# A change to a kernel

A Trainium2 kernel in raw Bass. Each change is traced through the code before it is run; then its result is given, and at the end why.

## The inputs

From the reference program:

~~~python
kernel_name = 'mk_recurrent_d2_jaxref_r4_da5a5f'
~~~

The reference program's inputs, by name, type and shape:

~~~text
L0_attn_x: float32 [8, 512, 256]
L0_attn_Wq: float32 [256, 1024]
L0_attn_Wk: float32 [256, 1024]
L0_attn_Wv: float32 [256, 1024]
L0_attn_Wo: float32 [1024, 256]
L0_attn_bo: float32 [256]
L0_ffn_w_gate: int32 [768, 256]
L0_ffn_w_up: int32 [768, 256]
L0_ffn_w_down: int32 [256, 768]
L1_attn_wq: float32 [256, 256]
L1_attn_bq: float32 [256]
L1_attn_wk: float32 [256, 256]
L1_attn_bk_: float32 [256]
L1_attn_wv: float32 [256, 256]
L1_attn_bv: float32 [256]
L1_attn_wo: float32 [256, 256]
L1_attn_bo: float32 [256]
L1_ffn_w1: float32 [8, 256, 704]
L1_ffn_w3: float32 [8, 256, 704]
L1_ffn_w2: float32 [8, 704, 256]
~~~

## The kernel

This version passes the check below. Parts that the changes do not touch are left out, as marked.

~~~python
from contextlib import ExitStack
import numpy as np
import concourse.bass as bass
from concourse import mybir
from concourse.alu_op_type import AluOpType as ALU
ACT = mybir.ActivationFunctionType
AXX = mybir.AxisListType.X
F32 = mybir.dt.float32
F32R = mybir.dt.float32r
BF16 = mybir.dt.bfloat16
I32 = mybir.dt.int32
P = 128
B, T, C = 8, 512, 256
NT = T // P
NC = C // P
# ... lines 16 to 22 left out
H1, D1 = 16, 16
NG1 = 4
# ... lines 25 to 29 left out
S3 = 3 * D1
# ... lines 31 to 44 left out
    def sb(self, name, shape, dt=F32):
        return self.ctx.enter_context(self.nc.sbuf_tensor(name, shape, dt))
    def ps(self, name, shape, dt=F32):
        return self.ctx.enter_context(self.nc.psum_tensor(name, shape, dt))
    def sem(self, name):
        return self.ctx.enter_context(self.nc.semaphore(name))
def setup_constants(nc, m, c):
    c.ident = m.sb("ident", [P, P])
# ... lines 53 to 69 left out
    c.wq_hi = m.sb("wq_hi", [P, NC, NP0 * PC0], F32R)
    c.wq_lo = m.sb("wq_lo", [P, NC, NP0 * PC0], F32R)
# ... lines 72 to 78 left out
    c.rope = m.sb("rope", [P, NT, 3, D0 // 2])
    c.bo = m.sb("bo", [P, C])
# ... lines 81 to 168 left out
def layer0(nc, m, c, io):
    with ExitStack() as ctx:
        t = Mem(nc, ctx)
        x = t.sb("x", [P, 2 * NT, C])
        xn = t.sb("xn", [P, NT, C])
# ... lines 174 to 182 left out
        qs = t.sb("qs", [P, 2, T], F32R)
# ... lines 184 to 211 left out
        proj_done = t.sem("proj_done")
# ... lines 213 to 232 left out
        so_done = t.sem("so_done")
        mul_done = t.sem("mul_done")
        stats1_done = t.sem("stats1_done")
        SLOT = (3, 0, 3, 0)
        FOUR = (3, 0, 1, 2)
        HALF = (slice(0, D0), slice(D0, 2 * D0))
# ... lines 239 to 242 left out
        with nc.Block() as block:
# ... lines 244 to 305 left out
                def project(hp, i, bank):
                    cols = bass.ds(hp * PC0, PC0)
                    for k in range(NC):
                        xh, xl = (a[:, k, i * P:(i + 1) * P] for a in (xt_hi, xt_lo))
                        pe.matmul(w[:, bank, 0:PC0], xh, c.wq_hi[:, k, cols], start=(k == 0), stop=False)
                        pe.matmul(w[:, bank, 0:PC0], xh, c.wq_lo[:, k, cols], start=False, stop=False)
                        mm = pe.matmul(w[:, bank, 0:PC0], xl, c.wq_hi[:, k, cols], start=False, stop=(k == NC - 1))
                    mm.then_inc(proj_done, 1)
# ... lines 314 to 415 left out
                def out_project(i, pairs):
                    for k in pairs:
                        oh, ol = (a[:, k, i * P:(i + 1) * P] for a in (ho_hi, ho_lo))
                        pe.matmul(w[:, FOUR[i], 0:C], oh, c.wo_hi[:, k, :], start=(k == 0), stop=False)
                        pe.matmul(w[:, FOUR[i], 0:C], oh, c.wo_lo[:, k, :], start=False, stop=False)
                        mm = pe.matmul(w[:, FOUR[i], 0:C], ol, c.wo_hi[:, k, :], start=False, stop=(k == NP0 - 1))
                    if NP0 - 1 in pairs:
                        mm.then_inc(wo_done, 1)
# ... lines 424 to 483 left out
                def take_v(n, hp, i, bank):
                    act.wait_ge(proj_done, NT * n + i + 1)
                    act.copy(v_ring[:, hp % 4 * NT + i, :], w[:, bank, 4 * D0:PC0]).then_inc(v_done, 1)
# ... lines 487 to 675 left out
            def _(pool):
# ... lines 677 to 720 left out
                pool.sem_inc(av_done, 1)
                pool.sem_inc(o_lo_done, 1)
                for i in range(NT):
# ... lines 724 to 729 stand in the diff
        r1, r3 = (t.sb(f"raw{n}", [P, NC, width]) for n, width in ((1, FP1), (3, FM1)))
        r2 = t.sb("raw2", [P, NF1, C])
        w1h, w1l = ((first, t.sb(n, [P, NC, FP1], F32R)) for first, n in ((c.w1h0, "w1h1"), (c.w1l0, "w1l1")))
# ... lines 733 to 735 left out
        sg_hid = t.sb("sg_hid", [P, 2, 2, T])
        sg, hid = sg_hid[:, 0], sg_hid[:, 1]
        SPLIT = 3
# ... lines 739 to 745 stand in the diff
        shift = t.sb("shift1", [P, B * NT])
# ... lines 747 to 777 left out
        a_bias_in = t.sem("a_bias_in")
# ... lines 779 to 787 stand in the diff
            return slice(FR1, P) if f == NF1 - 1 else slice(0, P)
        with nc.Block() as block:
            @block.sync
            def _(sp):
# ... lines 792 to 811 left out
                def store(e):
                    for i in range(NT):
                        sp.wait_ge(g_done, NT * e + i + 1)
                        dst = io.gate1.rearrange("b (e k) c -> e b k c", e=E1)[bass.ds(e, 1), 2 * i:2 * i + 2]
                        sp.dma_start(dst.rearrange("o b k c -> (o b) k c"), go[:, i, :]).then_inc(g_stored, 16)
                for b in range(B):
                    sp.dma_start(xa[b], io.x1[b].rearrange("(t p) c -> p t c", p=P)).then_inc(x_in[b], 16)
                    if b == B // 2 - 1:
# ... lines 820 to 826 stand in the diff
                sp.wait_ge(xt_lo_done, NC * B)
                sp.dma_start(io.xt1_lo, c.xt1_lo[:].bitcast(F32)).then_inc(xt_stored, 16)
# ... lines 829 to 833 left out
                sp.dma_start(r1[:], io.wqkv1.rearrange("(c p) n -> p c n", p=P)).then_inc(a_w_in, 16)
                sp.wait_ge(hi2, E1)
                sp.wait_ge(lo2, E1)
# ... lines 837 to 842 stand in the diff
                pool.memset(c.sel[2 * S3:P], 0.0).then_inc(sel_set, 1)
                pool.wait_ge(sel_set, 1)
                for row in (0, 2):
                    for e in range(2):
# ... lines 847 to 858 stand in the diff
                        pool.tensor_tensor(hl[:, f, :], hid[:, f % 2, :], hh[:, f, :].bitcast(F32),
                                           ALU.subtract).then_inc(hid_lo_done, 1)
            @block.scalar
            def _(act):
# ... lines 863 to 910 left out
                for b in range(B):
# ... lines 912 to 920 left out
                    if b == SPLIT:
                        act.wait_ge(w13_in, 48)
                        act.copy(w1h[0][:], r1[:]).then_inc(hi13, 1)
                        act.copy(w3h[0][:], r3[:]).then_inc(hi13, 1)
                turned_hi(B - 1)
                act.wait_ge(w2_in, 48)
# ... lines 927 to 932 stand in the diff
                    if part < 2:
                        dve.wait_ge(hi13, 2 * e + part + 1)
                        hi, lo, raw = ((w1h, w1l, r1), (w3h, w3l, r3))[part]
                        dve.tensor_tensor(lo[u][:], raw[:], hi[u][:].bitcast(F32), ALU.subtract).then_inc(lo13, 1)
                    else:
                        dve.wait_ge(hi2, e + 1)
                        dve.tensor_tensor(w2l[u][:], r2[:], w2h[u][:].bitcast(F32), ALU.subtract).then_inc(lo2, 1)
                def split_attention(part):
                    dve.wait_ge(a_hi_done, part + 1)
# ... lines 942 to 949 stand in the diff
                        dve.tensor_tensor(c.w2l0[:, 0:NC, :], r2[:, 0:NC, :], c.w2h0[:, 0:NC, :].bitcast(F32), ALU.subtract).then_inc(a_lo_done, 1)
# ... lines 951 to 996 left out
                turned_lo(B - 1)
# ... lines 998 to 1009 stand in the diff
                    return xt[:, k, :].rearrange("p (b e k) -> p b e k", b=B, e=E1)[:, :, bass.ds(e, 1), :].rearrange("p b o k -> p b (o k)")
                def ffn(e, u):
                    pe.wait_ge(hi13, 2 * e + 2)
                    pe.wait_ge(lo13, 2 * e + 2)
                    for f in range(NF1):
                        cols = slice(f * P, (f + 1) * P)
# ... lines 1016 to 1047 left out
                for b in range(B):
# ... lines 1049 to 1052 left out
                    for k in range(NC):
                        for i in range(NT):
                            mm = pe.transpose(dn[:, b % 2 * NC + k, i * P:(i + 1) * P], xn[:, b % 2, i, k * P:(k + 1) * P], c.ident[:])
# ... lines 1056 to 1090 stand in the diff
        pt = t.sb("pt1", [P, 2, HG, NT, T])
        nm = t.sb("nm", [P, 2, NT, HG])
        sn = t.sb("sn", [P, NT, 4, 2 * D1], F32R)
# ... lines 1094 to 1096 left out
        ot_hi, ot_lo = (t.sb(n, [P, NC, T], F32R) for n in ("ot_hi", "ot_lo"))
# ... lines 1098 to 1101 left out
        pn = t.ps("pn", [P, 512])
        w = t.ps("w1a", [P, 2, 512])
        sn_hi_done = t.sem("a_sn_hi_done")
        xs_in = t.sem("a_xs_in")
        xg_in = t.sem("a_xg_in")
        x_stored = t.sem("a_x_stored")
        x_done = t.sem("a_x_done")
# ... lines 1109 to 1125 stand in the diff
        av_done = t.sem("a_av_done")
# ... lines 1127 to 1131 left out
        ot_hi_done = t.sem("a_ot_hi_done")
        ot_lo_done = t.sem("a_ot_lo_done")
# ... lines 1134 to 1142 stand in the diff
                def load_xs(b):
                    sp.dma_start(xs_hi[:].bitcast(F32), io.xt1_hi[:, :, bass.ds(b * T, T)]).then_inc(xs_in, 16)
                    sp.dma_start(xs_lo[:].bitcast(F32), io.xt1_lo[:, :, bass.ds(b * T, T)]).then_inc(xs_in, 16)
                def load_xg(b):
                    for dst, src in ((x1, io.x1), (g1, io.gate1)):
                        sp.dma_start(dst[:], src[bass.ds(b, 1)].rearrange("o (t p) c -> p (o t) c", p=P)).then_inc(xg_in, 16)
                def store(b):
# ... lines 1150 to 1185 stand in the diff
                        if i == 0:
                            pool.wait_ge(xg_in, 32 * b + 32)
# ... lines 1188 to 1238 stand in the diff
                              start=True, stop=True).then_inc(st_done, 1)
# ... lines 1240 to 1249 left out
                def turn_n(q):
                    pe.wait_ge(sn_done, q + 1)
                    if not isinstance(q, int) or q > 3:
                        pe.wait_ge(on_done, q - 2)
                    for i in range(NT):
                        mm = pe.transpose(pn[:, i * P:(i + 1) * P], sn[:, i].rearrange("p a b -> p (a b)").bitcast(F32), c.ident[:])
# ... lines 1256 to 1274 stand in the diff
                        oh, ol = (a[:, k, i * P:(i + 1) * P] for a in (ot_hi, ot_lo))
                        pe.matmul(w[:, i % 2, 0:C], oh, wo_hi[:, k, :], start=(k == 0), stop=False)
                        pe.matmul(w[:, i % 2, 0:C], oh, wo_lo[:, k, :], start=False, stop=False)
                        mm = pe.matmul(w[:, i % 2, 0:C], ol, wo_hi[:, k, :], start=False, stop=(k == NC - 1))
                    mm.then_inc(out_done, 1)
                def group(b, g, first=False, last=False):
# ... lines 1281 to 1287 stand in the diff
                                score(q + 1, (g + 1) % NG1, h + 1, i)
# ... lines 1289 to 1333 stand in the diff
                    for g in range(NG1):
                        group(b, g, first=b == 0, last=b == B - 1)
                q = NG1 * B - 1
# ... lines 1337 to 1346 left out
            def _(dve):
# ... lines 1348 to 1352 left out
                def split_n(q, g):
# ... lines 1354 to 1357 left out
                    dve.wait_ge(sn_hi_done, q + 1)
# ... lines 1359 to 1366 stand in the diff
                    dve.reciprocal(inv[:], v[:, :, :, D1:D1 + 1]).then_inc(inv_done, 1)
# ... lines 1368 to 1382 stand in the diff
                    dve.tensor_tensor(so[:, i % 2, :], w[:, i % 2, 0:C], bo[:], ALU.add).then_inc(so_done, 1)
                def group(b, g, first=False, last=False):
# ... lines 1385 to 1391 stand in the diff
                        for i in range(NT):
                            if h < HG - 1 and more1:
# ... lines 1394 to 1421 stand in the diff
                take_n(0, 0)
                for b in range(B):
                    for g in range(NG1):
# ... lines 1425 to 1431 stand in the diff
            def _(act):
# ... lines 1433 to 1494 stand in the diff
                for q in (NG1 * B - 2, NG1 * B - 1):
# ... lines 1496 to 1498 left out
def program(nc, io):
    with ExitStack() as ctx:
# ... lines 1501 to 1503 left out
        with ExitStack() as inner:
            m0 = Mem(nc, inner)
            load_layer0(nc, m0, c, io)
# ... lines 1507 to 1518 stand in the diff
            experts(nc, c, io)
        attention1(nc, c, io)
def kernel(**inputs):
# ... lines 1522 to 1527 left out
    arrays = {
# ... lines 1529 to 1532 left out
        "wg0": a["L0_ffn_w_gate"].T,
        "wu0": a["L0_ffn_w_up"].T,
        "wd0": a["L0_ffn_w_down"].T,
        "rope": rope_tables(),
        "wqkv1": np.concatenate([a["L1_attn_wq"].T, a["L1_attn_wk"].T, a["L1_attn_wv"].T], 1),
        "bqkv1": np.concatenate([a["L1_attn_bq"], a["L1_attn_bk_"], a["L1_attn_bv"]]),
        "wo1": a["L1_attn_wo"].T,
        "bo1": a["L1_attn_bo"],
        "w1": a["L1_ffn_w1"],
        "w3": a["L1_ffn_w3"],
        "w2": a["L1_ffn_w2"],
    }
    nc = bacc.Bacc("TRN2", target_bir_lowering=False, num_devices=1)
    io = Names()
    arrays = {"in_" + k: np.ascontiguousarray(v) for k, v in arrays.items()}
    aps = {k: nc.dram_tensor(k, v.shape, mybir.dt.from_np(v.dtype), kind="ExternalInput").ap() for k, v in arrays.items()}
    (io.x, io.wqkv0, io.wo0, io.bo0, io.wg0, io.wu0, io.wd0, io.rope, io.wqkv1, io.bqkv1, io.wo1, io.bo1,
     io.w1, io.w3, io.w2) = aps.values()
    io.x1 = nc.dram_tensor("x1_scratch", (B, T, C), F32, kind="Internal").ap()
# ... lines 1552 to 1557 stand in the diff
    return r.results[0]["out_dram"]
~~~

## The check

Each version is built for the chip and then run in the instruction-level simulator with its race detector on. The run must end, and the outputs must be finite and agree with the reference within bounds. A version can fail by a data race, a semaphore race, a deadlock, NaN or inf, wrong values, a read of memory that it has not written, or a refusal by the build. The simulator fills memory that was never written with NaN and refuses most reads of bytes that still belong to an earlier tile.

## Change 1, to the kernel above

~~~diff
--- before.py
+++ after.py
@@ -724,6 +724,29 @@
                     rotate(0, i)
                 for b in range(B):
                     row(b, last=b == B - 1)
+def project_z(pe, c, n, s, out, xs):
+    cols = slice(s * C + n % 2 * P, s * C + n % 2 * P + P)
+    for k in range(NC):
+        pe.matmul(out, c.w1h0[:, k, cols], xs[0][:, k, :], start=(k == 0), stop=False)
+        pe.matmul(out, c.w1h0[:, k, cols], xs[1][:, k, :], start=False, stop=False)
+        mm = pe.matmul(out, c.w1l0[:, k, cols], xs[0][:, k, :], start=False, stop=(k == NC - 1))
+    mm.then_inc(c.z_done, 1)
+def round_z(act, c, n, s, src):
+    act.wait_ge(c.z_done, 2 * n + s + 1)
+    if n > 0:
+        act.wait_ge(c.z_stored, 96 * n)
+    act.activation(c.zt[:, 0, s, :], src, ACT.Identity, bias=c.bz[:, 2 * s + n % 2:2 * s + n % 2 + 1], scale=1.0).then_inc(c.zt_hi_done, 1)
+def rest_z(dve, c, n, s, src):
+    dve.wait_ge(c.zt_hi_done, 2 * n + s + 1)
+    dve.scalar_tensor_tensor(out=c.zt[:, 1, s, :], in0=src, scalar=c.bz[:, 2 * s + n % 2:2 * s + n % 2 + 1],
+                             in1=c.zt[:, 0, s, :].bitcast(F32), op0=ALU.add, op1=ALU.subtract).then_inc(c.zt_lo_done, 1)
+def store_z(sp, c, io, n):
+    for s, parts in enumerate(((0, 1, 0), (0, 0, 1))):
+        sp.wait_ge(c.zt_hi_done, 2 * n + s + 1)
+        sp.wait_ge(c.zt_lo_done, 2 * n + s + 1)
+        for r, part in enumerate(parts):
+            dst = io.z1[n % 2, s].rearrange("h (r d) t -> h r d t", d=D1)[:, r]
+            sp.dma_start(dst, c.zt[:, part, s, :].bitcast(F32)).then_inc(c.z_stored, 16)
 def experts(nc, c, io):
     with ExitStack() as ctx:
         t = Mem(nc, ctx)
@@ -739,7 +762,7 @@
         rows = [h[:].bitcast(F32).rearrange("p f t -> p (f t)")[:, r * NT * C:(r + 1) * NT * C] for h in (hh, hl) for r in range(3)]
         rows += [sg_hid[:, r].rearrange("p s t -> p (s t)") for r in range(2)]
         xa = [r.rearrange("p (t c) -> p t c", c=C) for r in rows]
-        xn = c.qn[:].rearrange("p t n -> p (t n)")[:, 0:2 * NT * C].rearrange("p (r t n) -> p r t n", r=2, t=NT)
+        xn = c.zt[:].bitcast(F32).rearrange("p l w n -> p (l w n)").rearrange("p (r t n) -> p r t n", r=2, t=NT)
         aggr = t.sb("aggr1", [P, B * NT, 2])
         dev = t.sb("dev1", [P, B * NT])
         rstd = t.sb("rstd1", [P, B * NT])
@@ -779,9 +802,6 @@
         a_bias_done = t.sem("a_bias_done")
         a_hi_done = t.sem("a_hi_done")
         a_lo_done = t.sem("a_lo_done")
-        a_proj_done = t.sem("a0_proj_done")
-        a_qn_done = t.sem("a0_qn_done")
-        own_set = t.sem("own_set")
         sel_set = t.sem("sel_set")
         GU1 = 2 * NF1 - 1
         def rows_of(f):
@@ -820,7 +840,8 @@
                         load13(0)
                 load2(0)
                 load(1)
-                sp.dma_start(c.bqkv1[:], io.bqkv1.partition_broadcast(P)).then_inc(a_bias_in, 16)
+                sp.dma_start(c.bz[:], io.bqkv1[0:2 * C].rearrange("(j p) -> p j", p=P)).then_inc(a_bias_in, 16)
+                sp.dma_start(c.bv1[:], io.bqkv1[2 * C:3 * C].partition_broadcast(P)).then_inc(a_bias_in, 16)
                 sp.dma_start(c.bo1[:], io.bo1.partition_broadcast(P)).then_inc(a_bias_in, 16)
                 sp.wait_ge(xt_hi_done, NC * B)
                 sp.dma_start(io.xt1_hi, c.xt1_hi[:].bitcast(F32)).then_inc(xt_stored, 16)
@@ -837,6 +858,7 @@
                 sp.dma_start(r2[:, 0:NC, :], io.wo1.rearrange("(c p) n -> p c n", p=P)).then_inc(a_w_in, 16)
                 store(E1 - 2)
                 store(E1 - 1)
+                store_z(sp, c, io, 0)
                 sp.wait_ge(xt_stored, 32)
             @block.gpsimd
             def _(pool):
@@ -847,12 +869,6 @@
                         pool.affine_select(out=c.sel[2 * S3:P, e, :], in_=c.sel[2 * S3:P, e, :], compare_op=ALU.not_equal, fill=1.0,
                                            base=-(row + e), pattern=[[0, T]], channel_multiplier=1).then_inc(sel_set, 1)
                     pool.wait_ge(sel_set, 3 + row)
-                pool.memset(c.own[:], 1.0).then_inc(own_set, 1)
-                pool.wait_ge(own_set, 1)
-                for e, (base, sign) in enumerate(((S3 - 1, -1), (-S3, 1))):
-                    pool.affine_select(out=c.own[:, e:e + 1], in_=c.own[:, e:e + 1], compare_op=ALU.is_ge, fill=0.0,
-                                       base=base, pattern=[[0, 1]], channel_multiplier=sign).then_inc(own_set, 1)
-                pool.wait_ge(own_set, 3)
                 for e in range(E1):
                     for f in range(NF1 - 1):
                         pool.wait_ge(hid_hi_done, NF1 * e + f + 1)
@@ -927,6 +943,9 @@
                 act.copy(w2h[0][:], r2[:]).then_inc(hi2, 1)
                 for e in range(E1):
                     ffn(e, e % 2, last=e == E1 - 1)
+                act.wait_ge(a_bias_done, 1)
+                for s in range(2):
+                    round_z(act, c, 0, s, w[:, s, :])
             @block.vector
             def _(dve):
                 def split(e, u, part):
@@ -942,8 +961,8 @@
                     if part == 0:
                         dve.scalar_tensor_tensor(out=c.w1l0[:, :, 0:C], in0=r1[:, :, 0:C], scalar=0.25,
                                                  in1=c.w1h0[:, :, 0:C].bitcast(F32), op0=ALU.mult, op1=ALU.subtract).then_inc(a_lo_done, 1)
-                        dve.wait_ge(a_bias_in, 32)
-                        dve.tensor_scalar(c.bqkv1[:, 0:C], c.bqkv1[:, 0:C], 0.25, None, ALU.mult).then_inc(a_bias_done, 1)
+                        dve.wait_ge(a_bias_in, 48)
+                        dve.tensor_scalar(c.bz[:, 0:2], c.bz[:, 0:2], 0.25, None, ALU.mult).then_inc(a_bias_done, 1)
                     elif part == 1:
                         dve.tensor_tensor(c.w1l0[:, :, C:], r1[:, :, C:], c.w1h0[:, :, C:].bitcast(F32), ALU.subtract).then_inc(a_lo_done, 1)
                     else:
@@ -998,12 +1017,8 @@
                 split(0, 0, 2)
                 for e in range(E1):
                     ffn(e, e % 2, last=e == E1 - 1)
-                dve.wait_ge(a_bias_done, 1)
-                for i in range(NT):
-                    for j, (at, width) in enumerate(((0, 2 * C), (2 * C, C))):
-                        dve.wait_ge(a_proj_done, 2 * i + j + 1)
-                        dve.tensor_tensor(c.qn[:, i, at:at + width], w[:, (2 * i + j) % 4, 0:width], c.bqkv1[:, at:at + width],
-                                          ALU.add).then_inc(a_qn_done, 1)
+                for s in range(2):
+                    rest_z(dve, c, 0, s, w[:, s, :])
             @block.tensor
             def _(pe):
                 def tokens(xt, k, e):
@@ -1056,35 +1071,22 @@
                         mm.then_inc(xn_turned, 1)
                 pe.wait_ge(xt_hi_done, NC * B)
                 pe.wait_ge(xt_lo_done, NC * B)
-                def project0(i):
-                    for j, (at, width) in enumerate(((0, 2 * C), (2 * C, C))):
-                        if i > 1:
-                            pe.wait_ge(a_qn_done, 2 * i + j - 3)
-                        out = w[:, (2 * i + j) % 4, 0:width]
-                        for k in range(NC):
-                            xh, xl = (a[:, k, i * P:(i + 1) * P] for a in (c.xt1_hi, c.xt1_lo))
-                            cols = slice(at, at + width)
-                            pe.matmul(out, xh, c.w1h0[:, k, cols], start=(k == 0), stop=False)
-                            pe.matmul(out, xh, c.w1l0[:, k, cols], start=False, stop=False)
-                            mm = pe.matmul(out, xl, c.w1h0[:, k, cols], start=False, stop=(k == NC - 1))
-                        mm.then_inc(a_proj_done, 1)
                 for e in range(E1):
                     ffn(e, e % 2)
                 pe.wait_ge(a_hi_done, 2)
                 pe.wait_ge(a_lo_done, 2)
-                for i in range(NT):
-                    project0(i)
+                for s in range(2):
+                    project_z(pe, c, 0, s, w[:, s, :], (c.xt1_hi[:, :, 0:T], c.xt1_lo[:, :, 0:T]))
 def attention1(nc, c, io):
     HG = H1 // NG1
     with ExitStack() as ctx:
         t = Mem(nc, ctx)
         wq_hi, wq_lo, wo_hi, wo_lo = c.w1h0, c.w1l0, c.w2h0, c.w2l0
-        qn, bqkv, bo, own, sel = c.qn, c.bqkv1, c.bo1, c.own, c.sel
+        bv, bo, sel = c.bv1, c.bo1, c.sel
         xs_hi, xs_lo = (t.sb(n, [P, NC, T], F32R) for n in ("xs_hi", "xs_lo"))
         x1 = t.sb("x1_sb", [P, NT, C])
         g1 = t.sb("g1_sb", [P, NT, C])
-        zq = t.sb("zq1", [P, NT, HG, 3, D1], F32R)
-        zk = t.sb("zk1", [P, NT, HG, 3, D1], F32R)
+        vn = t.sb("vn", [P, NT, C])
         qb = t.sb("qb", [P, NG1, 2, T], F32R)
         kb = t.sb("kb", [P, NG1, HG, T], F32R)
         vs = t.sb("vs", [P, NT, H1, 2 * D1])
@@ -1109,17 +1111,17 @@
         zs_set = t.sem("a_zs_set")
         sel_copied = t.sem("a_sel_copied")
         vs_set = t.sem("a_vs_set")
-        proj_done = t.sem("a_proj_done")
-        qn_done = t.sem("a_qn_done")
-        z_hi_done = t.sem("a_z_hi_done")
-        z_lo_done = t.sem("a_z_lo_done")
-        z_turned = t.sem("a_z_turned")
-        stack_done = t.sem("a_stack_done")
+        kz_dve = t.sem("a_kz_dve")
+        kz_pool = t.sem("a_kz_pool")
+        vp_done = t.sem("a_vp_done")
+        vn_done = t.sem("a_vn_done")
+        stack_in = t.sem("a_stack_in")
         s_done = t.sem("a_s_done")
         max_done = t.sem("a_max_done")
         sn_done = t.sem("a_sn_done")
         n_turned = t.sem("a_n_turned")
-        n_done = t.sem("a_n_done")
+        n_dve = t.sem("a_n_dve")
+        n_act = t.sem("a_n_act")
         st_done = t.sem("a_st_done")
         exp_done = t.sem("a_exp_done")
         vs_done = t.sem("a_vs_done")
@@ -1134,9 +1136,9 @@
         out_done = t.sem("a_out_done")
         so_done = t.sem("a_so_done")
         mul_done = t.sem("a_mul_done")
-        TURNS = ((0, 0), (0, 1), (0, 3), (1, 1))
-        STACKS = ((0, 0), (0, 1), (0, 3), (1, 0), (1, 1), (1, 2))
-        PROJECTIONS = ((1, 3), (2, 0), (2, 2), (2, 3))
+        Z_PE, Z_ACT, Z_DVE = ((0, 2), (2, 0)), ((0, 3), (2, 1)), ((1, 1), (2, 2))
+        V_PE, V_DVE = ((1, 0), (1, 3), (2, 1), (2, 3)), ((1, 1), (2, 0), (2, 2), (3, 0))
+        O_PE, O_DVE = ((0, 2), (1, 1), (2, 0), (2, 3)), ((0, 3), (1, 2), (2, 1), (3, 0))
         with nc.Block() as block:
             @block.sync
             def _(sp):
@@ -1150,36 +1152,57 @@
                     sp.wait_ge(x_done, NT * b + NT + 2)
                     sp.dma_start(io.out[bass.ds(b, 1)].rearrange("o (t p) c -> p (o t) c", p=P), x1[:]).then_inc(x_stored, 16)
                     sp.wait_ge(x_stored, 16 * b + 16)
-                load_xs(1)
+                def load_stacks(q):
+                    n, g = q // 2, q % NG1
+                    sp.wait_ge(c.z_stored, 96 * n + 96)
+                    if q < NG1:
+                        sp.wait_ge(kz_pool, g + 1)
+                    else:
+                        sp.wait_ge(st_done, 16 * (q - NG1) + 16)
+                    zq, zk = (io.z1[n % 2, s, g % 2 * HG:(g % 2 + 1) * HG].rearrange("(a e) r t -> e r a t", e=2) for s in range(2))
+                    for e in range(2):
+                        rows = slice(e * S3, (e + 1) * S3)
+                        sp.dma_start(qb[rows, g].bitcast(F32), zq[e]).then_inc(stack_in, 16)
+                        sp.dma_start(kb[rows, g].rearrange("p (a e) t -> p e a t", e=2)[:, e].bitcast(F32), zk[e]).then_inc(stack_in, 16)
+                def store_half(b, u):
+                    if b > 0:
+                        sp.wait_ge(stack_in, 64 * (NG1 * (b - 1) + 2 * u + 2))
+                    store_z(sp, c, io, 2 * b + u)
+                sp.wait_ge(kz_dve, 1)
+                load_stacks(0)
+                load_xs(0)
+                load_stacks(1)
                 sp.wait_ge(c.g_stored, 16 * NT * E1)
                 load_xg(0)
-                for b in range(B - 2):
-                    sp.wait_ge(proj_done, 2 * NT * b + 4 * NT)
-                    load_xs(b + 2)
-                    store(b)
-                    load_xg(b + 1)
-                store(B - 2)
-                load_xg(B - 1)
+                store_half(0, 1)
+                load_stacks(2)
+                load_stacks(3)
+                sp.wait_ge(vp_done, NT)
+                load_xs(1)
+                for b in range(B):
+                    if b < B - 1:
+                        store_half(b + 1, 0)
+                        load_stacks(NG1 * (b + 1))
+                        load_stacks(NG1 * (b + 1) + 1)
+                        store_half(b + 1, 1)
+                        load_stacks(NG1 * (b + 1) + 2)
+                        if b < B - 2:
+                            load_xs(b + 2)
+                        load_stacks(NG1 * (b + 1) + 3)
+                    if b > 0:
+                        store(b - 1)
+                        load_xg(b)
                 store(B - 1)
             @block.gpsimd
             def _(pool):
                 pool.sem_inc(x_done, 2)
-                pool.sem_inc(proj_done, 2 * NT)
-                pool.sem_inc(qn_done, 2 * NT)
+                pool.memset(kb[0:2 * S3, 0, HG // 2:HG].bitcast(F32), 0.0).then_inc(kz_pool, 1)
+                for g in range(1, NG1):
+                    pool.memset(kb[0:2 * S3, g].bitcast(F32), 0.0).then_inc(kz_pool, 1)
                 pool.memset(sn[:].bitcast(F32), 0.0).then_inc(zs_set, 1)
                 pool.memset(vs[:], 0.0).then_inc(vs_set, 1)
                 pool.wait_ge(vs_set, 1)
                 pool.memset(vs[:, :, :, D1:D1 + 1], 1.0).then_inc(vs_set, 1)
-                def split_z(b, g):
-                    q = NG1 * b + g
-                    src = qn[:, :, g * HG * D1:(g + 1) * HG * D1]
-                    pool.wait_ge(z_hi_done, 4 * q + 2)
-                    pool.tensor_tensor(zq[:, :, :, 1, :], src.rearrange("p t (h d) -> p t h d", d=D1),
-                                       zq[:, :, :, 0, :].bitcast(F32), ALU.subtract).then_inc(z_lo_done, 1)
-                    pool.wait_ge(z_hi_done, 4 * q + 4)
-                    ks = qn[:, :, C + g * HG * D1:C + (g + 1) * HG * D1]
-                    pool.tensor_tensor(zk[:, :, :, 2, :], ks.rearrange("p t (h d) -> p t h d", d=D1),
-                                       zk[:, :, :, 0, :].bitcast(F32), ALU.subtract).then_inc(z_lo_done, 1)
                 def finish(b):
                     for i in range(NT):
                         pool.wait_ge(so_done, NT * b + i + 1)
@@ -1188,51 +1211,49 @@
                         pool.tensor_tensor(so[:, i % 2, :], so[:, i % 2, :], g1[:, i, :], ALU.mult).then_inc(mul_done, 1)
                         pool.wait_ge(mul_done, NT * b + i + 1)
                         pool.tensor_tensor(x1[:, i, :], x1[:, i, :], so[:, i % 2, :], ALU.add).then_inc(x_done, 1)
-                def row(b, first=False, last=False):
-                    for g in range(NG1):
-                        if not (last and g > 0):
-                            split_z(b + (g + 3) // NG1, (g + 3) % NG1)
-                        if g == 2 and not first:
-                            finish(b - 1)
-                for g in range(3):
-                    split_z(0, g)
                 for b in range(B):
-                    row(b, first=b == 0, last=b == B - 1)
-                finish(B - 1)
+                    finish(b)
             @block.tensor
             def _(pe):
-                def project(b, i):
-                    for j, (at, width) in enumerate(((0, 2 * C), (2 * C, C))):
-                        if i > 0:
-                            pe.wait_ge(qn_done, 2 * NT * b + 2 * i - 1 + j)
-                        else:
-                            pe.wait_ge(stack_done, 6 * (NG1 * b - 1) + 4 + 2 * j)
-                        for k in range(NC):
-                            xh, xl = (a[:, k, i * P:(i + 1) * P] for a in (xs_hi, xs_lo))
-                            cols = slice(at, at + width)
-                            pe.matmul(w[:, j, 0:width], xh, wq_hi[:, k, cols], start=(k == 0), stop=False)
-                            pe.matmul(w[:, j, 0:width], xh, wq_lo[:, k, cols], start=False, stop=False)
-                            mm = pe.matmul(w[:, j, 0:width], xl, wq_hi[:, k, cols], start=False, stop=(k == NC - 1))
-                        mm.then_inc(proj_done, 1)
-                def turn_z(q, j, bank_read):
-                    if j == 0:
-                        pe.wait_ge(z_hi_done, 4 * q + 4)
-                        pe.wait_ge(z_lo_done, 2 * q + 2)
-                    pe.wait_ge(bank_read[0], bank_read[1])
-                    for i in range(NT):
-                        src = (zq, zk)[j // 2][:, i, j % 2 * 2:j % 2 * 2 + 2].rearrange("p h s d -> p (h s d)")
-                        mm = pe.transpose(w[0:2 * S3, j % 2, i * P:(i + 1) * P], src.bitcast(F32), c.ident[:])
-                    mm.then_inc(z_turned, 1)
+                def project_half(b, u, s):
+                    bank = w[:, s, :]
+                    if s == 0:
+                        pe.wait_ge(xs_in, 32 * b + 32)
+                    if b == 0:
+                        pe.wait_ge(vn_done, NT // 2 + s + 1)
+                    elif u == 1 and b == 1:
+                        pe.wait_ge(vn_done, NT * b + NT // 2 + s + 1)
+                    elif u == 1:
+                        pe.wait_ge(ot_lo_done, NC * (b - 2) + s + 1)
+                    elif b < 3:
+                        pe.wait_ge(c.zt_lo_done, 2 * (2 * b - 1) + s + 1)
+                    else:
+                        pe.wait_ge(so_done, NT * (b - 3) + NT // 2 + s + 1)
+                    project_z(pe, c, 2 * b + u, s, bank, (xs_hi, xs_lo))
+                def project_v(b, i):
+                    if i > 1:
+                        pe.wait_ge(vn_done, NT * b + i - 1)
+                    elif b > 0:
+                        pe.wait_ge(c.zt_lo_done, 4 * b + i + 1)
+                    else:
+                        pe.wait_ge(xs_in, 32)
+                    for k in range(NC):
+                        xh, xl = (a[:, k, i * P:(i + 1) * P] for a in (xs_hi, xs_lo))
+                        pe.matmul(w[:, i % 2, 0:C], xh, wq_hi[:, k, 2 * C:], start=(k == 0), stop=False)
+                        pe.matmul(w[:, i % 2, 0:C], xh, wq_lo[:, k, 2 * C:], start=False, stop=False)
+                        mm = pe.matmul(w[:, i % 2, 0:C], xl, wq_hi[:, k, 2 * C:], start=False, stop=(k == NC - 1))
+                    mm.then_inc(vp_done, 1)
                 def score(q, g, h, i):
-                    if h < 2 and i == 0:
-                        pe.wait_ge(stack_done, 6 * q + (3 if h == 0 else 6))
+                    if h == 0 and i == 0:
+                        pe.wait_ge(stack_in, 64 * q + 64)
                     n = 16 * q + 4 * h + i
                     pe.wait_ge(max_done, n)
                     pe.matmul(ps[:, i % 2, :], qb[0:2 * S3, g, h // 2, i * P:(i + 1) * P], kb[0:2 * S3, g, h, :],
                               start=True, stop=True).then_inc(s_done, 1)
                 def score_t(q, g, h, i):
                     if h == 0 and i == 0:
-                        pe.wait_ge(n_done, 2 * q + 2)
+                        pe.wait_ge(n_dve, q + 1)
+                        pe.wait_ge(n_act, q + 1)
                     n = 16 * q + 4 * h + i
                     pe.wait_ge(exp_done, n)
                     pe.matmul(pst[:, i % 2, :], kb[:, g, h, i * P:(i + 1) * P], qb[:, g, h // 2, :],
@@ -1256,19 +1277,26 @@
                     mm.then_inc(n_turned, 1)
                 def turn_o(q, n_turns):
                     pe.wait_ge(ou_done, q + 1)
-                    pe.wait_ge(n_done, 2 * n_turns)
+                    pe.wait_ge(n_dve, n_turns)
+                    pe.wait_ge(n_act, n_turns)
                     for i in range(NT):
                         mm = pe.transpose(pn[:, i * P:(i + 1) * P], ou[:, i * P:(i + 1) * P], c.ident[:])
                     mm.then_inc(o_turned, 1)
                 def turn_on(b, k):
                     if k == 0:
                         pe.wait_ge(on_done, NG1 * b + NG1)
+                    if b < B - 2:
+                        pe.wait_ge(vn_done, NT * (b + 2) + NT // 2 + k + 1)
+                    else:
+                        pe.wait_ge(so_done, NT * (b - 1) + NT // 2 + k + 1)
                     for i in range(NT):
                         mm = pe.transpose(w[:, k, i * P:(i + 1) * P], on[:, i, k * P:(k + 1) * P], c.ident[:])
                     mm.then_inc(on_turned, 1)
                 def out_project(b, i):
                     if i < 2:
                         pe.wait_ge(ot_lo_done, NC * b + NC)
+                        if b < B - 2:
+                            pe.wait_ge(c.zt_lo_done, 4 * (b + 2) + 2 + i + 1)
                     else:
                         pe.wait_ge(so_done, NT * b + i - 1)
                     for k in range(NC):
@@ -1281,7 +1309,6 @@
                     q = NG1 * b + g
                     more1, more2 = (not (last and g + n >= NG1) for n in (1, 2))
                     back1, back2 = (not (first and g < n) for n in (1, 2))
-                    projects = g == 1 and not last
                     for h in range(HG):
                         for i in range(NT):
                             if h < HG - 1 and more1:
@@ -1289,45 +1316,27 @@
                             elif h == HG - 1 and more2:
                                 score(q + 2, (g + 2) % NG1, 0, i)
                             score_t(q, g, h, i)
-                            if (h, i) in TURNS and more2:
-                                j = TURNS.index((h, i))
-                                if j < 2 and g == 2 and not first:
-                                    bank_read = (ot_lo_done, NC * b)
-                                elif j < 2 and g == 3 and not first:
-                                    bank_read = (so_done, NT * b)
-                                else:
-                                    bank_read = (stack_done, 6 * (q + 2) + (-2, 0, 1, 2)[j])
-                                turn_z(q + 2, j, bank_read)
-                            if (h, i) in PROJECTIONS and projects:
-                                if (h, i) == PROJECTIONS[0]:
-                                    pe.wait_ge(xs_in, 32 * b + 32)
-                                    pe.wait_ge(z_lo_done, 2 * q + 6)
-                                project(b + 1, PROJECTIONS.index((h, i)))
+                            if g % 2 == 0 and (h, i) in Z_PE and not last:
+                                project_half(b + 1, g // 2, Z_PE.index((h, i)))
+                            if g == 1 and (h, i) in V_PE and not last:
+                                project_v(b + 1, V_PE.index((h, i)))
+                            if g == 3 and (h, i) in O_PE and not first:
+                                out_project(b - 1, O_PE.index((h, i)))
                             if h == 1 and i == 2 and back2:
                                 turn_o(q - 2, q + 1)
-                            if h == HG - 1:
-                                if i == 1 and more1:
-                                    turn_n(q + 1)
-                                if g == 1 and not first and i >= 2:
-                                    if last:
-                                        pe.wait_ge(stack_done, 6 * (q + 2) + 3 + i)
-                                    else:
-                                        pe.wait_ge(qn_done, 2 * NT * (b + 1) + 5 + i)
-                                    turn_on(b - 1, i - 2)
-                                if g == 2 and not first:
-                                    if i < 2 and not last:
-                                        pe.wait_ge(stack_done, 6 * (q + 2) + 5 + i)
-                                    out_project(b - 1, i)
+                            if h == HG - 1 and i == 1 and more1:
+                                turn_n(q + 1)
+                            if h == HG - 1 and g == 1 and not first and i >= 2:
+                                turn_on(b - 1, i - 2)
                         if back1:
                             weigh(q - 1, (g + 3) % NG1, h, b + 1 if g else b)
-                for j in range(4):
-                    turn_z(0, j, (qn_done, 2 * NT) if j < 2 else (stack_done, j - 1))
                 for n in range(HG + 1):
                     for i in range(NT):
                         score(n // HG, n // HG, n % HG, i)
-                        if n < 2 and i % 2:
-                            j = 2 * n + i // 2
-                            turn_z(1, j, (stack_done, 6 + (-2, 0, 1, 2)[j]))
+                        if n == 1:
+                            project_v(0, i)
+                        if n == 2 and i % 2:
+                            project_half(0, 1, i // 2)
                 pe.wait_ge(sel_copied, NG1)
                 turn_n(0)
                 for b in range(B):
@@ -1359,8 +1368,7 @@
                     dve.tensor_tensor(sn[:, :, 0:2, 2:4], v, sn[:, :, 0:2, 0:2].bitcast(F32), ALU.subtract).then_inc(sn_done, 1)
                 def take_n(q, g):
                     dve.wait_ge(n_turned, q + 1)
-                    for a in range(2):
-                        dve.tensor_copy(qb[2 * S3:P, g, a, :], pn[2 * D1 * a:2 * D1 * (a + 1), :]).then_inc(n_done, 1)
+                    dve.tensor_copy(qb[2 * S3:P, g, 0, :], pn[0:2 * D1, :]).then_inc(n_dve, 1)
                 def take_o(q, g):
                     dve.wait_ge(o_turned, q + 1)
                     v = pn[:].rearrange("p (t h d) -> p t h d", t=NT, h=HG)
@@ -1368,15 +1376,14 @@
                     dve.wait_ge(inv_done, q + 1)
                     dve.tensor_tensor(on[:, :, g * HG * D1:(g + 1) * HG * D1].rearrange("p t (h d) -> p t h d", h=HG),
                                       v[:, :, :, 0:D1], inv[:].to_broadcast([P, NT, HG, D1]), ALU.mult).then_inc(on_done, 1)
-                def take_proj(b, i):
-                    for j, (at, width) in enumerate(((0, 2 * C), (2 * C, C))):
-                        dve.wait_ge(proj_done, 2 * NT * b + 2 * i + j + 1)
-                        dve.tensor_tensor(qn[:, i, at:at + width], w[:, j, 0:width], bqkv[:, at:at + width],
-                                          ALU.add).then_inc(qn_done, 1)
-                def split_ot(b):
-                    for k in range(NC):
-                        dve.wait_ge(ot_hi_done, NC * b + k + 1)
-                        dve.tensor_tensor(ot_lo[:, k, :], w[:, k, :], ot_hi[:, k, :].bitcast(F32), ALU.subtract).then_inc(ot_lo_done, 1)
+                def take_v(b, i):
+                    dve.wait_ge(vp_done, NT * b + i + 1)
+                    if b > 0:
+                        dve.wait_ge(vs_done, b)
+                    dve.tensor_tensor(vn[:, i, :], w[:, i % 2, 0:C], bv[:], ALU.add).then_inc(vn_done, 1)
+                def split_ot(b, k):
+                    dve.wait_ge(ot_hi_done, NC * b + k + 1)
+                    dve.tensor_tensor(ot_lo[:, k, :], w[:, k, :], ot_hi[:, k, :].bitcast(F32), ALU.subtract).then_inc(ot_lo_done, 1)
                 def take_out(b, i):
                     dve.wait_ge(out_done, NT * b + i + 1)
                     dve.wait_ge(x_done, NT * b + i + 1)
@@ -1385,7 +1392,6 @@
                     q = NG1 * b + g
                     more1, more2 = (not (last and g + n >= NG1) for n in (1, 2))
                     back2 = not (first and g < 2)
-                    projects = g == 1 and not last
                     for h in range(HG):
                         if h == HG - 1 and more1:
                             split_n(q + 1, g + 1)
@@ -1394,28 +1400,29 @@
                                 maximum(q + 1, g + 1, h + 1, i)
                             elif h == HG - 1 and more2:
                                 maximum(q + 2, g, 0, i)
-                            if (h, i) in PROJECTIONS and projects:
-                                if (h, i) == PROJECTIONS[0]:
-                                    dve.wait_ge(vs_done, b + 1)
-                                    dve.wait_ge(z_lo_done, 2 * q + 6)
-                                take_proj(b + 1, PROJECTIONS.index((h, i)))
+                            if g == 2 and h == 0 and i < NC and not first:
+                                split_ot(b - 1, i)
+                            if g % 2 == 0 and (h, i) in Z_DVE and not last:
+                                s = Z_DVE.index((h, i))
+                                rest_z(dve, c, 2 * (b + 1) + g // 2, s, w[:, s, :])
+                            if g == 1 and (h, i) in V_DVE and not last:
+                                take_v(b + 1, V_DVE.index((h, i)))
+                            if g == 3 and (h, i) in O_DVE and not first:
+                                take_out(b - 1, O_DVE.index((h, i)))
                             if h == 1 and i == 3 and back2:
                                 take_o(q - 2, (g + 2) % NG1)
-                            if h == HG - 1:
-                                if i == 1 and more1:
-                                    take_n(q + 1, (g + 1) % NG1)
-                                if g == 1 and not first and i == 3:
-                                    split_ot(b - 1)
-                                if g == 2 and not first:
-                                    take_out(b - 1, i)
+                            if h == HG - 1 and i == 1 and more1:
+                                take_n(q + 1, (g + 1) % NG1)
+                dve.memset(kb[0:2 * S3, 0, 0:HG // 2].bitcast(F32), 0.0).then_inc(kz_dve, 1)
                 dve.memset(inv[:], 0.0).then_inc(max_done, 1)
-                for g in range(NG1):
-                    dve.tensor_copy(kb[2 * S3:P, g].rearrange("p (a e) t -> p a e t", e=2),
-                                    sel[2 * S3:P].unsqueeze(1).to_broadcast([P - 2 * S3, 2, 2, T])).then_inc(sel_copied, 1)
                 dve.wait_ge(zs_set, 1)
                 for h in range(HG):
                     for i in range(NT):
                         maximum(0, 0, h, i)
+                        if h == 1:
+                            take_v(0, i)
+                        if h == 3 and i < 2:
+                            rest_z(dve, c, 1, i, w[:, i, :])
                 split_n(0, 0)
                 for i in range(NT):
                     maximum(1, 1, 0, i)
@@ -1425,7 +1432,8 @@
                         group(b, g, first=b == 0, last=b == B - 1)
                 for q in (NG1 * B - 2, NG1 * B - 1):
                     take_o(q, q % NG1)
-                split_ot(B - 1)
+                for k in range(NC):
+                    split_ot(B - 1, k)
                 for i in range(NT):
                     take_out(B - 1, i)
             @block.scalar
@@ -1433,62 +1441,51 @@
                 def exps(q, g, h, i):
                     act.wait_ge(st_done, 16 * q + 4 * h + i + 1)
                     act.activation(pt[:, g % 2, h, i, :], pst[:, i % 2, :], ACT.Exp).then_inc(exp_done, 1)
-                def split_z(b, g):
-                    q = NG1 * b + g
-                    if g == 0:
-                        act.wait_ge(qn_done, 2 * NT * b + 2 * NT)
-                    act.wait_ge(z_turned, 4 * q)
-                    qs = qn[:, :, g * HG * D1:(g + 1) * HG * D1].rearrange("p t (h d) -> p t h d", d=D1)
-                    for j in (0, 2):
-                        act.copy(zq[:, :, :, j, :], qs).then_inc(z_hi_done, 1)
-                    ks = qn[:, :, C + g * HG * D1:C + (g + 1) * HG * D1].rearrange("p t (h d) -> p t h d", d=D1)
-                    for j in (0, 1):
-                        act.copy(zk[:, :, :, j, :], ks).then_inc(z_hi_done, 1)
-                def take_stack(q, g, j):
-                    rows = slice(0, 2 * S3)
-                    if j < 2:
-                        act.wait_ge(z_turned, 4 * q + j + 1)
-                        act.copy(qb[rows, g, j, :], w[rows, j, :]).then_inc(stack_done, 1)
-                    else:
-                        h = j - 2
-                        act.wait_ge(z_turned, 4 * q + 3 + h // 2)
-                        act.mul(kb[rows, g, h, :], w[rows, h // 2, :], own[rows, h % 2:h % 2 + 1]).then_inc(stack_done, 1)
+                def take_n(q, g):
+                    act.wait_ge(n_turned, q + 1)
+                    act.copy(qb[2 * S3:P, g, 1, :], pn[2 * D1:4 * D1, :]).then_inc(n_act, 1)
                 def take_o(q):
                     act.wait_ge(av_done, q + 1)
                     act.wait_ge(o_turned, q)
                     act.copy(ou[:], po[:]).then_inc(ou_done, 1)
                 def pass_v(b):
-                    act.wait_ge(qn_done, 2 * NT * b + 2 * NT)
+                    act.wait_ge(vn_done, NT * b + NT)
                     act.wait_ge(av_done, NG1 * b)
-                    act.copy(vs[:, :, :, 0:D1], qn[:, :, 2 * C:].rearrange("p t (h d) -> p t h d", d=D1)).then_inc(vs_done, 1)
+                    act.copy(vs[:, :, :, 0:D1], vn[:].rearrange("p t (h d) -> p t h d", d=D1)).then_inc(vs_done, 1)
                 def turn_on(b, k):
                     act.wait_ge(on_turned, NC * b + k + 1)
                     act.copy(ot_hi[:, k, :], w[:, k, :]).then_inc(ot_hi_done, 1)
                 def group(b, g, first=False, last=False):
                     q = NG1 * b + g
-                    more2, more3 = (not (last and g + n >= NG1) for n in (2, 3))
+                    more1 = not (last and g + 1 >= NG1)
                     back2 = not (first and g < 2)
                     for h in range(HG):
                         if h == 0 and g == 1 and not first:
                             pass_v(b)
-                        if h == HG - 1 and more3:
-                            split_z(b + (g + 3) // NG1, (g + 3) % NG1)
                         for i in range(NT):
                             exps(q, g, h, i)
                             if h == 0 and i == 0 and back2:
                                 take_o(q - 2)
-                            if (h, i) in STACKS and more2:
-                                take_stack(q + 2, (g + 2) % NG1, STACKS.index((h, i)))
+                            if g % 2 == 0 and (h, i) in Z_ACT and not last:
+                                s = Z_ACT.index((h, i))
+                                round_z(act, c, 2 * (b + 1) + g // 2, s, w[:, s, :])
+                            if h == HG - 1 and i == 1 and more1:
+                                take_n(q + 1, (g + 1) % NG1)
                             if h == HG - 1 and g == 1 and not first and i >= 2:
                                 turn_on(b - 1, i - 2)
+                def pick(g):
+                    act.copy(kb[2 * S3:P, g].rearrange("p (a e) t -> p a e t", e=2),
+                             sel[2 * S3:P].unsqueeze(1).to_broadcast([P - 2 * S3, 2, 2, T])).then_inc(sel_copied, 1)
+                pick(0)
+                pick(1)
                 act.wait_ge(vs_set, 2)
+                pass_v(0)
+                for s in range(2):
+                    round_z(act, c, 1, s, w[:, s, :])
+                pick(2)
+                pick(3)
                 act.copy(ou[:, 0:1], c.ident[:, 0:1]).then_inc(exp_done, 1)
-                for g in range(2):
-                    split_z(0, g)
-                    for j in range(6):
-                        take_stack(g, g, j)
-                split_z(0, 2)
-                pass_v(0)
+                take_n(0, 0)
                 for b in range(B):
                     for g in range(NG1):
                         group(b, g, first=b == 0, last=b == B - 1)
@@ -1507,12 +1504,16 @@
             layer0(nc, m0, c, io)
         c.w1h0, c.w1l0 = (m.sb(n, [P, NC, FP1], F32R) for n in ("w1h0", "w1l0"))
         c.w2h0, c.w2l0 = (m.sb(n, [P, NF1, C], F32R) for n in ("w2h0", "w2l0"))
-        c.qn = m.sb("qn", [P, NT, 3 * C])
-        c.bqkv1 = m.sb("bqkv1", [P, 3 * C])
+        c.zt = m.sb("zt", [P, 2, 2, T], F32R)
+        c.bz = m.sb("bz", [P, 4])
+        c.bv1 = m.sb("bv1", [P, C])
         c.bo1 = m.sb("bo1_sb", [P, C])
-        c.own = m.sb("own", [P, 2])
         c.sel = m.sb("sel", [P, 2, T])
         c.g_stored = m.sem("g_stored")
+        c.z_done = m.sem("z_done")
+        c.zt_hi_done = m.sem("zt_hi_done")
+        c.zt_lo_done = m.sem("zt_lo_done")
+        c.z_stored = m.sem("z_stored")
         with ExitStack() as inner:
             m1 = Mem(nc, inner)
             c.xt1_hi, c.xt1_lo = (m1.sb(n, [P, NC, B * T], F32R) for n in ("xt1_hi", "xt1_lo"))
@@ -1552,6 +1553,7 @@
     io.gate1 = nc.dram_tensor("gate1_scratch", (B, T, C), F32, kind="Internal").ap()
     io.xt1_hi = nc.dram_tensor("xt1_hi_scratch", (P, NC, B * T), F32, kind="Internal").ap()
     io.xt1_lo = nc.dram_tensor("xt1_lo_scratch", (P, NC, B * T), F32, kind="Internal").ap()
+    io.z1 = nc.dram_tensor("z1_scratch", (2, 2, H1 // 2, S3, T), F32, kind="Internal").ap()
     io.out = nc.dram_tensor("out_dram", (B, T, C), F32, kind="ExternalOutput").ap()
     program(nc, io)
     r = run_bass_kernel_spmd(nc, [arrays], core_ids=[0])
~~~

### Trace

**1. Inventory, in diff order.**
- New helpers: `project_z`, `round_z`, `rest_z` and `store_z`, with semaphores `z_done`, `zt_hi_done`, `zt_lo_done`, `z_stored`.
- `experts`: `xn` now views `c.zt`. Biases go to `bz` [P,4] and `bv1`. `own` and its affine selects go. `project0` becomes two `project_z` calls into `w` banks 0 and 1.
- `attention1`: `qn`, `zq`, `zk` and the PE turns go. `vn`, the scratch `z1`, `load_stacks` (semaphore `stack_in`) and `store_half` arrive.
- `kb` is zeroed by DVE and Pool (`kz_dve`, `kz_pool`). `n_done` splits into `n_dve` and `n_act`. Bank schedules become `Z_*`, `V_*`, `O_*`.
- `program` and `kernel`: new tiles, semaphores and `z1_scratch`.

**2. Sizes.** `zt` holds 2·2·512 = 2048 words per partition. `xn` needs 2·4·256 = 2048, so the view fits. `qn` at 12288 bytes gives way to 8192, and `zq`+`zk` at 6144 bytes to `vn` at 4096. Space shrinks.

**3. Bias.** There are three DMAs on `a_bias_in`, and DVE waits 48. It scales `bz[:, 0:2]`, the q columns. `round_z` follows `a_bias_done`, and `rest_z` follows `zt_hi_done`, so DVE's read of its own write goes through two semaphores. Column `2*s + n%2` matches `s*C + n%2*P`. Closed.

**4. Layout.** Parts (0,1,0) for q and (0,0,1) for k give hi·hi + lo·hi + hi·lo, as the removed `zq`/`zk` did. `n = q//2` and `g%2*HG` select the right four of eight heads. Head 2a+e goes to rows e·48 of `kb[:, g, 2a+e]`; the other 48 of the first 96 rows are zeros from the memsets. `load_stacks(0)` follows `kz_dve` 1 and `kz_pool` 1, the others `kz_pool` g+1. Every byte that score reads is written.

**5. `zt` reuse.** Does `round_z(n)` overwrite a tile being stored? It waits `z_stored` 96·n, and each `store_z` issues six DMAs of 16. Before the next `store_z`, a `load_stacks` on sp waits 96n+96, so these counts are exact. `rest_z` is behind `round_z`.

**6. `z1` reuse.** Store n=2b+u overwrites what stacks up to 4(b-1)+2u+1 read. `store_half` waits 64·(4(b-1)+2u+2). For b=1, u=0 that is 128, stacks 0 and 1. The number is right if the semaphore counts only those; see step 10.

**7. PSUM banks of `w`.** Start: `project_half(0,1,s)` waits `vn_done` 3+s, the last V reads. b=1, u=0 waits `zt_lo_done` 3+s (n=1). b=2, u=0 waits 7+s (n=3). b=3, u=0 waits `so_done` 3+s, from `out_project(0)` in group (1,3). u=1 with b=1 waits `vn_done` 7+s; later ones wait `ot_lo_done` 2(b-2)+s+1. `turn_on(b)` waits V of b+2, and for b=6 or 7 it waits `so_done` of the previous row. `out_project(b, i<2)` waits `zt_lo_done` 4(b+2)+3+i, which is n=2(b+2)+1. Each names the last reader of the bank. `take_n` has DVE on `pn` partitions 0–31 and ACT on 32–63: the Trainium skill's PSUM page says different quadrants of one bank do not collide.

**8. `xs` and `vn`.** `load_xs(1)` follows `store_half(0,1)`, whose `zt_hi_done` waits imply `z_done` 4. Later `load_xs(b+2)` follows `load_stacks(4b+6)`, which waits on the store of n=2b+3. So both earlier readers are done, and `xs_in` never has two rows in flight. `take_v(b)` waits `vs_done` b. Closed.

**9. Deadlock.** In the prologue ACT does pick, `pass_v(0)` (needs `vn_done` 4, DVE at h=1), then `round_z(1)` (PE at n=2). DVE's `rest_z` is at h=3. PE then waits `sel_copied` 4 after its scores. In a middle row, score(4b+4) is issued in group (b,2) h=3, and its load needs only group (b,0) and n=2b+2. `load_stacks(4b+7)` needs group (b,3), and its score comes in group (b+1,1). `store(b-1)` follows `out_project(b-1)` in group (b,3). At the end `project_half` is off by `not last`. No cycle.

**10. `stack_in`.** Each `load_stacks` issues four DMAs of +16 on this one semaphore. PE waits `pe.wait_ge(stack_in, 64 * q + 64)`. Is load q finished when load q+1 is issued? sp runs `load_stacks(0)`, `load_xs(0)`, `load_stacks(1)`. Before the second, sp waits `z_stored` 96 (already met) and `kz_pool` 2. Neither implies that load 0 has landed. Eight DMAs can be in flight while score(0) waits for 64: three from load 0 with one from load 1 give 64, with one `qb` or `kb` part missing.

Does one issuing queue close it? The skill's DMA page says completion is not FIFO per issuing engine, and that two in-flight DMAs sharing a semaphore can satisfy an intermediate wait early. So the queue does not close it.

**11. Elsewhere on `stack_in`.** `load_stacks(2)` and `(3)` wait `z_stored` 192 and `kz_pool`, not `stack_in`. `store_half(1,0)` then waits 128 with 256 in total issued. In row b, loads 4b+4 and 4b+5 are separated only by `st_done` of group 4b+1, which does not depend on load 4b+4: score(4b+4) comes later. The contrast is `x_in[b]` in the kept code, one semaphore per load in flight, and `xs_in`, kept exact by step 8.

**12. Other DMAs.** `xg_in` is exact, since `load_xg(b)` follows `store(b-1)`. The `bz` load has a stride of 128 elements on the DRAM side, many small descriptors; whether the builder objects is not shown.

**13. Weighing.** Data layout, banks and progress hold. The one open fault is `stack_in`: waits of 64q+64 that different DMAs' increments can meet. It exists from the first score on and does not depend on values. A detector that treats increments of one queue as ordered would let it pass. The forecast is a semaphore race on `stack_in`.

Verdict before the run: it fails with a semaphore race (chance of passing: 36 in 100).

### Result

The version was refused by the build.

~~~text
ValueError: Your last dimension for in_bqkv1 ap.ap=[[1, 128], [128, 4]] isn't contiguous! This results in O(n) DMAs for 1 element each. Fix or silence with `dma_start(..., allow_slow_non_contiguous=True)` or `with nc.allow_non_contiguous_dma(reason=...)`, which add [1, 1] padding
  line 1558, in kernel: program(nc, io)
  line 1520, in program: experts(nc, c, io)
  line 810, in experts: @block.sync
  line 843, in _: sp.dma_start(c.bz[:], io.bqkv1[0:2 * C].rearrange("(j p) -> p j", p=P)).then_inc(a_bias_in, 16)
~~~

## Trying a fix

The message refuses the source of `sp.dma_start(c.bz[:], io.bqkv1[0:2 * C].rearrange("(j p) -> p j", p=P))`. Its pattern `[[1, 128], [128, 4]]` gives 128 partitions of step 1 and a last dimension of 4 elements 128 apart, so each element is a run of its own. Step 12 noticed this stride of 128 and left open whether the build objects. Change 1 set it off: the replaced load broadcast rows, while `bz` wants element j*128 + p in partition p, column j. The repair can make column j the contiguous dimension in DRAM without silencing the refusal. `kernel` already lays out weights on the host, so a [128, 4] input made there supplies this and leaves a single DMA and the count of 48. The printed `z1` loads and stores keep t last and contiguous, so they need no such change.

~~~diff
--- before.py
+++ after.py
@@ -841,5 +841,5 @@
                 load2(0)
                 load(1)
-                sp.dma_start(c.bz[:], io.bqkv1[0:2 * C].rearrange("(j p) -> p j", p=P)).then_inc(a_bias_in, 16)
+                sp.dma_start(c.bz[:], io.bz1).then_inc(a_bias_in, 16)
                 sp.dma_start(c.bv1[:], io.bqkv1[2 * C:3 * C].partition_broadcast(P)).then_inc(a_bias_in, 16)
                 sp.dma_start(c.bo1[:], io.bo1.partition_broadcast(P)).then_inc(a_bias_in, 16)
@@ -1543,4 +1543,5 @@
         "w3": a["L1_ffn_w3"],
         "w2": a["L1_ffn_w2"],
+        "bz1": np.concatenate([a["L1_attn_bq"], a["L1_attn_bk_"]]).reshape(4, P).T,
     }
     nc = bacc.Bacc("TRN2", target_bir_lowering=False, num_devices=1)
@@ -1549,5 +1550,5 @@
     aps = {k: nc.dram_tensor(k, v.shape, mybir.dt.from_np(v.dtype), kind="ExternalInput").ap() for k, v in arrays.items()}
     (io.x, io.wqkv0, io.wo0, io.bo0, io.wg0, io.wu0, io.wd0, io.rope, io.wqkv1, io.bqkv1, io.wo1, io.bo1,
-     io.w1, io.w3, io.w2) = aps.values()
+     io.w1, io.w3, io.w2, io.bz1) = aps.values()
     io.x1 = nc.dram_tensor("x1_scratch", (B, T, C), F32, kind="Internal").ap()
     io.gate1 = nc.dram_tensor("gate1_scratch", (B, T, C), F32, kind="Internal").ap()
~~~

The array is 512 values reshaped to 4 by 128 and transposed; `np.ascontiguousarray` stores it as [128, 4], so each partition reads four adjacent elements and the refusal goes. The dictionary and the unpacking both gain one last entry. The bias count stays 48. What the refusal may have hidden is the open fault of step 10: `stack_in` counts DMAs of two loads in flight, and the race detector may well report it. Chance of passing: 35 in 100.

The patched version failed with a semaphore race.

~~~text
SemaphoreRace: PE (I-21414) waits for semaphore $213 a_stack_in >= 64, which can be met by SP (I-20852) (incremented it to 16), SP (I-20853) (incremented it to 32), SP (I-20854) (incremented it to 48), SP (I-20855) (incremented it to 64) and also by SP (I-20860) (incremented it to 80), SP (I-20861) (incremented it to 96), SP (I-20862) (incremented it to 112), SP (I-20863) (incremented it to 128): on hardware the wait may pass after either.
~~~

### A second try, on top of the first

The bias refusal is gone, and the fault of step 10 that it hid now shows. SP incremented `a_stack_in` to 64 by the four DMAs of `load_stacks(0)` (I-20852 to I-20855) and to 128 by those of `load_stacks(1)` (I-20860 to I-20863). Nothing in between waits for load 0, so increments of load 1 can fill the 64 that PE awaits in `score`. Change 1 put all loads on one semaphore. A repair can keep the counts of loads in flight apart. SP runs up to four ahead, so one semaphore per group g serves: load q + 4 waits for `st_done` 16*q + 16, which PE gives only after its wait for load q. `store_half(b, u)` rests on the same mixed total and needs groups 2u and 2u + 1, each at 64*b.

~~~diff
--- before.py
+++ after.py
@@ -1116,5 +1116,5 @@
         vp_done = t.sem("a_vp_done")
         vn_done = t.sem("a_vn_done")
-        stack_in = t.sem("a_stack_in")
+        stack_in = [t.sem(f"a_stack_in{g}") for g in range(NG1)]
         s_done = t.sem("a_s_done")
         max_done = t.sem("a_max_done")
@@ -1163,9 +1163,10 @@
                     for e in range(2):
                         rows = slice(e * S3, (e + 1) * S3)
-                        sp.dma_start(qb[rows, g].bitcast(F32), zq[e]).then_inc(stack_in, 16)
-                        sp.dma_start(kb[rows, g].rearrange("p (a e) t -> p e a t", e=2)[:, e].bitcast(F32), zk[e]).then_inc(stack_in, 16)
+                        sp.dma_start(qb[rows, g].bitcast(F32), zq[e]).then_inc(stack_in[g], 16)
+                        sp.dma_start(kb[rows, g].rearrange("p (a e) t -> p e a t", e=2)[:, e].bitcast(F32), zk[e]).then_inc(stack_in[g], 16)
                 def store_half(b, u):
                     if b > 0:
-                        sp.wait_ge(stack_in, 64 * (NG1 * (b - 1) + 2 * u + 2))
+                        for g in (2 * u, 2 * u + 1):
+                            sp.wait_ge(stack_in[g], 64 * b)
                     store_z(sp, c, io, 2 * b + u)
                 sp.wait_ge(kz_dve, 1)
@@ -1246,5 +1247,5 @@
                 def score(q, g, h, i):
                     if h == 0 and i == 0:
-                        pe.wait_ge(stack_in, 64 * q + 64)
+                        pe.wait_ge(stack_in[g], 64 * (q // NG1) + 64)
                     n = 16 * q + 4 * h + i
                     pe.wait_ge(max_done, n)
~~~

Every increment beyond an awaited total is now ordered after PE's wait, and SP's own waits come before it issues the next load of that group, so each count is exact. Three more semaphores are taken; the message shows the number $213 for `a_stack_in`, with some twenty still to follow. Progress is unchanged, since each wait asks for no load that was not asked for before. A further race elsewhere is possible, but the traced counts of `z_stored`, `xs_in` and the banks hold. Chance of passing: 77 in 100.

The patched version passed the check.

The run confirms that both faults are gone for the check: `bz` loads from a contiguous input, and each count on `stack_in[g]` names one load. The patched version was not run on a chip. The patch cures the fault: it adds no wait for a load that was not asked for before, and it costs three semaphores and one more kernel input. "Up to four ahead" in the second try is not the number of loads in flight. PE gives `st_done` 16*q + 16 only after its wait for load q + 2, so when load q + 4 is issued only load q + 3 can still be open before it. At the start, the store of n = 1 needs PE past its wait for load 0, so at most loads 1, 2 and 3 are open together. The hunk in `store_half` belongs to the repair: `stack_in` is now a list, and the old wait on the mixed total could pass on increments of later loads.

## Why change 1 failed

Two rules decide the case. The first comes from the builder's message: a plain `dma_start` whose last dimension is not contiguous is refused unless an allow flag is given. The Trainium skill's page on DMA gives the cost behind it: a strided last dimension lowers to one descriptor per element. Before the change, `partition_broadcast(P)` kept the last dimension contiguous.

The second rule is that a wait on an intermediate total of DMA increments is sound only if every increment it does not count is ordered after the wait, or after the increments that it counts. The same page states that completion is not FIFO per issuing engine, and it asks for one semaphore per in-flight slot. Before the change the stacks were built on chip by PE transposes and ACT copies, so no DMA was counted there. `stack_in` came with the change and had the fault from the start; the refusal hid it.

On a chip. The build refuses this version, so no program exists and nothing reaches a chip.

The trace in hindsight. Step 12 reached the right line, named the stride of 128 elements and the many small descriptors, and stopped at "whether the builder objects is not shown". It did not write out the pattern's last dimension for a DMA without an allow flag. The removed line loaded the same tensor with a contiguous last dimension, so this pattern was new. Step 13 then left this line out of its ranking, although a build refusal precedes any race.

The race of step 10 was real: once the refusal was gone, the run named `a_stack_in` and the loads that step 10 had paired. The forecast had the right second fault and missed the first. The counts of steps 5 to 8 that the patch left alone passed with it.

To carry over. When a change adds a `dma_start` with a `rearrange` on the DRAM side, write out its [step, count] pairs: a last dimension that isn't contiguous, such as `[128, 4]` here, with no allow flag, is refused by this builder. Do this before any race analysis, since a refusal comes first. It also hides any race, so a race already found still has to be mended.
